# A change to a kernel

A Trainium2 kernel in raw Bass. Each change is traced through the code before it is run; then its result is given, and at the end why.

## The inputs

The reference program's inputs, by name, type and shape:

~~~text
x: float32 [16, 256, 512]
ctx_2048: float32 [16, 256, 512]
g_xattn: float32 [2]
g_ffn: float32 [2]
L0_xattn_ssm_kernel: float32 [32, 512]
L0_xattn_D: float32 [32]
L0_ffn_sim_matrix: float32 [512, 32]
L0_ffn_gates: float32 [32]
L0_ffn_w_q: float32 [32, 64, 512]
L0_ffn_w_k: float32 [32, 64, 512]
L0_ffn_w_v: float32 [32, 64, 512]
L0_ffn_o_weights: float32 [32, 64, 512]
L1_ffn_w_router: float32 [512, 8]
L1_ffn_w_fc: float32 [8, 512, 512]
L1_ffn_w_proj: float32 [8, 512, 512]
~~~

## The kernel

This version passes the check below. Parts that the changes do not touch are left out, as marked.

~~~python
import numpy as np
from contextlib import ExitStack
import concourse.bass as bass
from concourse import mybir
F32 = mybir.dt.float32
F32R = mybir.dt.float32r
I32 = mybir.dt.int32
U32 = mybir.dt.uint32
ALU = mybir.AluOpType
ACT = mybir.ActivationFunctionType
AX = mybir.AxisListType
P = 128
B, T, C = 16, 256, 512
TH = T // P
# ... lines 15 to 20 left out
E0, EH = 32, 64
HQ, HR = 4, EH // 4
# ... lines 23 to 25 left out
UNITS = B * TH
# ... lines 27 to 29 left out
FALLBACK = E0 // 2
EPS = 1e-5
FMAX = float(np.finfo(np.float32).max)
def ap(view, offset, dims):
    return bass.AP(view.tensor, view.offset + offset, [list(view.ap[0])] + [list(d) for d in dims])
class Chain:
    def __init__(self, sem, eng):
        self.sem, self.eng, self.n = sem, eng, 0
    def inc(self, instruction):
        instruction.then_inc(self.sem, 1)
        self.n += 1
        return self.n
    def wait(self, count=None):
        self.eng.wait_ge(self.sem, self.n if count is None else count)
    def link(self, instruction):
        self.inc(instruction)
        self.wait()
    def restart(self):
        self.wait()
        self.eng.sem_clear(self.sem)
# ... lines 50 to 55 left out
def stats_steps(dve, chain, rows, stats, mv, ready=None):
    seen = {}
    def look(n):
        if ready:
            ready(n)
        seen[n] = chain.inc(dve.bn_stats(stats[:, n, :], rows[n]))
    def close(n):
        chain.wait(seen[n])
        chain.inc(dve.bn_aggr(mv[:, n, :], stats[:, n, :]))
    return [lambda n=n, f=f: f(n) for f in (look, close) for n in range(len(rows))]
def scale_steps(dve, chain, var, std, work, rstd, eps=EPS, mean=None, shift=None):
    last = []
    def then(op):
        if last:
            chain.wait(last[-1])
        last.append(chain.inc(op()))
    ops = [
        lambda: dve.reciprocal(rstd, std),
        lambda: dve.scalar_tensor_tensor(work, var, eps, rstd, ALU.add, ALU.mult),
        lambda: dve.tensor_tensor(work, work, rstd, ALU.mult),
        lambda: dve.tensor_scalar(work, work, -0.5, 1.5, ALU.mult, ALU.add),
        lambda: dve.tensor_tensor(rstd, rstd, work, ALU.mult)]
    if mean is not None:
        ops.append(lambda: dve.scalar_tensor_tensor(shift, mean, -1.0, rstd, ALU.mult, ALU.mult))
# ... lines 80 to 102 left out
def _build(nc, a, out, whole):
    def sem(name, ctx=whole):
        return ctx.enter_context(nc.semaphore(name))
    def sb(ctx, name, shape, dt=F32):
        return ctx.enter_context(nc.sbuf_tensor(name, shape, dt))[:]
    def pb(ctx, name, shape, dt=F32):
        return ctx.enter_context(nc.psum_tensor(name, shape, dt))[:]
# ... lines 110 to 118 left out
    gates = sb(whole, "gates", [P, 4])
    gates_raw = sb(whole, "gates_raw", [P, 4])
    eps = sb(whole, "eps", [P, 1])
    s_ident = sem("s_ident")
    s_eps = sem("s_eps")
    s_gates = sem("s_gates")
# ... lines 125 to 127 left out
    with ExitStack() as era1:
# ... lines 129 to 135 left out
        with ExitStack() as st:
# ... lines 137 to 141 left out
            rstd = [sb(st, f"rstd_{i}", [P, TH]) for i in range(2)]
# ... lines 143 to 146 left out
            s_x = [sem(f"s_x{i}", st) for i in range(2)]
            s_q, s_tr, s_ev, s_dve, s_mv, s_rs, s_std, s_kp, s_skip, s_kps, s_g = [sem(n, st) for n in (
                "s_q", "s_tr", "s_ev", "s_dve", "s_mv", "s_rs", "s_std", "s_kp", "s_skip", "s_kps", "s_g")]
# ... lines 150 to 167 left out
            def _(dve):
                chain = Chain(s_dve, dve)
# ... lines 170 to 172 left out
                def root(b, u, i):
                    dve.wait_ge(s_std, b + 1)
                    dve.wait_ge(s_q, b + 1)
                    return scale_steps(dve, chain, mv[u][:, :, 1], std[u], work[u], rstd[u], EPS, mv[u][:, :, 0], shift[u])
                def step(k):
# ... lines 178 to 180 left out
                    if k(1):
                        dve.sem_inc(s_mv, 1)
                    if k():
                        dve.sem_inc(s_rs, 1)
# ... lines 185 to 195 left out
            def _(act):
                act.wait_ge(s_eps, 1)
                act.wait_ge(s_g, 16)
                act.activation(gates, gates_raw, ACT.Tanh).then_inc(s_gates, 1)
                def norm(b, u, i):
                    act.wait_ge(s_rs, b + 1)
                    act.wait_ge(s_tr, b + 1)
                    for th, row in enumerate(x_rows(b)):
                        n = act.activation(qt[u][:, th, :], row, ACT.Identity, scale=rstd[u][:, th:th + 1], bias=shift[u][:, th:th + 1])
                    n.then_inc(s_q, 1)
                def root(b, u, i):
                    act.wait_ge(s_mv, b + 1)
                    act.activation(std[u], mv[u][:, :, 1], ACT.Sqrt, bias=eps).then_inc(s_std, 1)
                def keep(b, u, i):
# ... lines 210 to 213 left out
                    e.then_inc(s_ev, 1)
                def step(k):
                    both(k(1), root)
                    both(k(), norm)
# ... lines 218 to 220 left out
            def _(pe):
                pe.wait_ge(s_ident, 2)
                pe.sem_inc(s_tr, 2)
                pe.sem_inc(s_q, 2)
                pe.sem_inc(s_ev, 2)
                with pe.Fori(0, B // 2) as i:
                    for u in range(2):
                        b = 2 * i + u
                        pe.wait_ge(s_q, b + 3)
                        pe.wait_ge(s_ev, b + 1)
# ... lines 231 to 234 left out
        with ExitStack() as st:
# ... lines 236 to 242 left out
            s_kc = [sem(f"s_kc{i}", st) for i in range(2)]
            s_tp = [sem(f"s_tp{i}", st) for i in range(2)]
            s_kv = sem("s_kv", st)
            s_qc = sem("s_qc", st)
            s_y = sem("s_y", st)
            s_tt = sem("s_tt", st)
# ... lines 249 to 251 left out
            s_c, s_kh, s_kl, s_ks = [sem(n + "_2", st) for n in ("s_c", "s_kh", "s_kl", "s_ks")]
            s_dve = sem("s_dve2", st)
# ... lines 254 to 266 left out
            def _(pool):
                pool.sem_inc(s_kv, 4)
                pool.sem_inc(s_kl, 1)
                with pool.Fori(0, H0 // 2) as i:
# ... lines 271 to 284 left out
                    pool.tensor_tensor(kl.bitcast(F32R), ct, kh, ALU.subtract).then_inc(s_kl, 1)
# ... lines 286 to 322 left out
            def _(dve):
                chain = Chain(s_dve, dve)
# ... lines 325 to 327 left out
                def half_head(h, u, half):
# ... lines 329 to 336 left out
                    turned = chain.inc(dve.tensor_tensor(
                        ap(r, 1, [[W, n], [HD0 + 1, D4 - 1], [1, HD0]]), pairs(HD0, [[HD0, D4 - 1], [1, HD0]]),
                        columns(0, [[0, D4 - 1], [1, HD0]]), ALU.mult))
                    chain.inc(dve.tensor_tensor(ap(r, 0, [[W, n], [HD0 + 1, H4]]), pairs(D4 * HD0, [[1, H4]]),
                                                columns(H4, [[1, H4]]), ALU.mult))
                    chain.inc(dve.tensor_tensor(ap(r, 3 * HD0 + H4, [[W, n], [1, H4]]), pairs(D4 * HD0, [[1, H4]]),
# ... lines 343 to 346 left out
                    chain.inc(dve.tensor_tensor(x, pairs(3 * HD0, [[1, HD0]]), ap(r, 3 * HD0, [[W, n], [1, HD0]]), ALU.add))
                    chain.inc(dve.tensor_tensor(pairs(0, [[1, 3 * HD0]]), pairs(0, [[1, 3 * HD0]]),
# ... lines 349 to 352 left out
                    chain.inc(dve.tensor_tensor(ap(QT, h * HSTEP + half * HALFSTEP, [[HD0, n], [1, HD0]]),
                                                pairs(2 * HD0, [[1, HD0]]), x, ALU.add))
                def step(h, u):
                    for half in range(2):
                        half_head(h, u, half)
                        chain.restart()
                        dve.sem_inc(s_tt, 1)
                with dve.Fori(0, H0 // 2) as i:
                    for u in range(2):
                        step(2 * i + u, u)
        SR = sb(era1, "SR", [P, CB, B])
# ... lines 364 to 371 stand in the diff
            HELD = UNITS // 2
            WV = sb(st, "WV", [P, HR, C])
            room = sb(st, "room3", [P, 2 * GR * C])
            WOS = ap(room, 0, [[GR * C, 2], [C, GR], [1, C]])[0:HQ * B]
            WOin = ap(XN, 0, [[C, HR], [1, C]])
            spread = ap(room, 0, [[E0, UNITS], [1, E0]])
            mid = ap(room, 2 * C, [[1, C]])
            junk = ap(room, 3 * C, [[1, C]])
# ... lines 380 to 382 left out
            q = [ap(WV, i * TH * C, [[C, TH], [1, C]]) for i in range(2)]
            qh, ql = ([ap(WV, (2 + 3 * n + i) * TH * C, [[C, TH], [1, C]]) for i in range(3)] for n in range(2))
# ... lines 385 to 390 left out
            rstd = sb(st, "rstd3", [P, UNITS])
            shift = sb(st, "shift3", [P, UNITS])
            gr = sb(st, "gr3", [P, UNITS])
            wsum = sb(st, "wsum3", [P, HR])
            wneg = sb(st, "wneg3", [P, HR])
            ssum = sb(st, "ssum3", [P, 1])
            sim = sb(st, "sim", [P, CB, E0])
            sim2 = sb(st, "sim2", [P, CB, E0])
            sr2 = sb(st, "sr2", [P, CB, B])
            ones = sb(st, "ones4", [P, B])
            later, over, same = (WM[0:B].rearrange("p b k h -> p (b k h)")[:, n * E0 * E0:(n + 1) * E0 * E0]
                                 .rearrange("p (e f) -> p e f", f=E0) for n in range(3))
            eg = sb(st, "eg", [B, E0])
            t = {n: sb(st, n + "_4", [B, E0]) for n in ("esig", "sig", "logits", "gated", "mask", "rank", "z", "e", "rm")}
            nn = sb(st, "nn", [B, E0 + 1])
            ln = sb(st, "ln4", [B, E0 + 1])
            rn = sb(st, "rn", [B, E0 + 1])
            wk = sb(st, "wk", [B, E0 + 1])
            cnt = sb(st, "cnt", [B, 1])
            zmax = sb(st, "zmax", [B, 1])
            zsum = sb(st, "zsum", [B, 1])
            RB = sb(st, "RB", [P, HQ * B])
            pk = [pb(st, f"pk{i}", [P, C]) for i in range(8)]
            px, ph, pS, small = pk[0:3], pk[3:6], pk[6], pk[7]
            p_aff, p_n, p_e, p_rm = small[0:B, 0:E0], small[0:B, 64:65], small[0:B, 128:128 + E0], small[:, 192:192 + B]
            p_srt = small[:, 256:256 + CB * B]
            p_v = [pk[i].rearrange("p (a b) -> p a b", b=64) for i in range(2)]
            p_o = [pk[2 + i][0:HQ * B, :] for i in range(2)]
# ... lines 419 to 429 stand in the diff
            block = st.enter_context(nc.Block())
            CONS = 5 + 1 + HQ
            STEPS = 7
            def row(j):
                return ap(XN, j * ROW, [[1, C]])
            def turned(j):
                b, th = j // TH, j % TH
                base = (b // B8) * HALFSTEP + (b % B8) * HD0 + th * (H0 // TH) * HSTEP
                return ap(QT, base, [[BLKSTEP, CB], [HSTEP, H0 // TH], [1, HD0]])
            def rows_of(b):
                return ap(XN, TH * b * ROW, [[ROW, TH], [1, C]])
            def after(signal, eng, count):
                if count > 0:
                    eng.wait_ge(signal, count)
            @block.sync
# ... lines 445 to 457 stand in the diff
                    sp.wait_ge(s_wa, (n + 1) * GR)
                    for hq in range(HQ):
                        sp.dma_start(WO[:, hq * HR + n * GR:hq * HR + (n + 1) * GR, :],
                                     WOS[hq * B:(hq + 1) * B, n % 2]).then_inc(s_wst[n % 2], 16)
                for n in range(2):
                    sp.wait_ge(s_wst[n], 16 * HQ * HR // GR // 2)
                def load(s):
                    p = ORDER[s]
                    after(s_py, sp, 2 * TH * (s - 3))
# ... lines 467 to 473 stand in the diff
                    load(s)
                sp.wait_ge(s_wp2, HR)
                for b in range(HELD // TH):
                    sp.dma_start(rows_of(b), X1[b].rearrange("(th p) c -> p th c", p=P)).then_inc(s_back, 16)
                for s in range(PAIRSB):
                    for w in range(2):
                        store(2 * s + w)
                    if s + 4 < PAIRSB:
                        load(s + 4)
                for u in range(3):
                    sp.wait_ge(s_st[u], 32 * ((B - u + 2) // 3))
            @block.gpsimd
            def _(pool):
                def take(j):
                    after(s_t1, pool, j - 2)
                    pool.tensor_copy(ot[j % 3].rearrange("p k (h j) -> p k h j", j=HD0), turned(j)).then_inc(s_ot, 1)
                def newton(n, of, lo, hi):
                    steps = Chain(s_rs, pool)
                    steps.n = STEPS * n
                    r, w = guess[:, lo:hi], work[:, lo:hi]
                    pool.wait_ge(s_gs, 2 * n + 2)
                    steps.link(pool.tensor_scalar(w, mv[of][:, lo:hi, 1], EPS, None, ALU.add))
                    steps.link(pool.tensor_tensor(w, w, r, ALU.mult))
                    steps.link(pool.tensor_tensor(w, w, r, ALU.mult))
                    steps.link(pool.tensor_scalar(w, w, -0.5, 1.5, ALU.mult, ALU.add))
# ... lines 499 to 513 stand in the diff
                    pool.wait_ge(s_qh, n + 1)
                    after(s_st[n % 3], pool, 32 * (n // 3))
                    pool.tensor_tensor(ql[n % 3].bitcast(F32R), q[n % 2], qh[n % 3], ALU.subtract).then_inc(s_ql, 1)
                for j in range(3):
                    take(j)
                pool.memset(spread, 0.0).then_inc(s_con, 1)
                pool.memset(member, 0.0).then_inc(s_con, 1)
                pool.memset(ones, 1.0).then_inc(s_con, 1)
                pool.memset(RB, 0.0).then_inc(s_con, 1)
                pool.memset(later, 1.0).then_inc(s_con, 1)
                pool.wait_ge(s_con, 5)
                for g in range(HQ):
                    rows = member[g * E0:(g + 1) * E0, :]
                    pool.affine_select(out=rows, in_=rows, compare_op=ALU.not_equal, fill=1.0, base=g // 2,
                                       pattern=[[-1, B]], channel_multiplier=2).then_inc(s_con, 1)
# ... lines 529 to 548 stand in the diff
                    pe.wait_ge(s_ot, j + 1)
                    after(s_x1, pe, j - 2)
                    for k in range(CB):
                        m = pe.transpose(px[j % 3][:, k * P:(k + 1) * P], ot[j % 3][:, k, :], ident)
                    m.then_inc(s_t1, 1)
                def forth(j):
                    pe.wait_ge(s_x1, j + 1)
                    after(s_ev, pe, j - 2)
                    for k in range(CB):
                        m = pe.transpose(ph[j % 3][:, k * P:(k + 1) * P], ap(XN, j * ROW + k * P, [[1, P]]), ident)
# ... lines 559 to 565 stand in the diff
                    m.then_inc(s_srm, 1)
                def inner(s):
                    p = ORDER[s]
                    after(s_cb, pe, s - 1)
                    for k in range(CB):
                        for w in range(2):
                            b = 2 * p + w
                            m = pe.matmul(pc[s % 2][w * EH:(w + 1) * EH, 0:T].rearrange("p (h j) -> p h j", j=HD0),
                                          WM[:, b, k, :], columns_of(b, k), start=(k == 0), stop=(k == CB - 1))
                            if k == CB - 1:
                                m.then_inc(s_pc, 1)
                def outer(s):
                    pe.wait_ge(s_cb, s + 1)
                    pe.wait_ge(s_w[s % 4], 16 * (s // 4) + 16)
                    for th in range(TH):
                        n = TH * s + th
                        after(s_x1, pe, UNITS + 2 * (n - 2))
                        for w in range(2):
                            pe.matmul(py[n % 3][w], cb[s % 2][w * EH:(w + 1) * EH, th * P:(th + 1) * P],
                                      wo[s % 4][w * EH:(w + 1) * EH, :], start=True, stop=True).then_inc(s_py, 1)
                back(0)
                back(1)
                pe.wait_ge(s_e0, 1)
                pe.wait_ge(s_con, 5)
                for k in range(CB):
                    m = pe.matmul(p_e, ones, sim2[:, k, :], start=(k == 0), stop=(k == CB - 1))
                m.then_inc(s_pe, 1)
                for j in range(UNITS):
# ... lines 594 to 602 stand in the diff
                m.then_inc(s_pe, 1)
                pe.wait_ge(s_sr, 1)
                for k in range(CB):
                    pe.matmul(p_aff, SR[:, k, :], sim[:, k, :], start=(k == 0), stop=(k == CB - 1))
                for k in range(CB):
                    m = pe.matmul(p_n, sr2[:, k, :], ones[:, 0:1], start=(k == 0), stop=(k == CB - 1))
                m.then_inc(s_pe, 1)
                pe.wait_ge(s_rm, 1)
                for g in range(HQ):
                    m = pe.matmul(p_rm[g * E0:(g + 1) * E0, :], t["rm"], ident[0:B, 0:B], start=True, stop=True)
                m.then_inc(s_pe, 1)
                pe.wait_ge(s_rb, 1)
                pe.wait_ge(s_act, 1 + 2 * HR)
                pe.wait_ge(s_wo, 16 * HQ)
                pe.wait_ge(s_ev, UNITS)
                for r in range(HR):
                    if r >= 2:
                        pe.wait_ge(s_wa, r - 1)
                    pe.matmul(p_o[r % 2], RB, WOin[:, r, :], start=True, stop=True).then_inc(s_wp2, 1)
                for r in range(HR):
                    if r >= 4 and r % 2 == 0:
                        pe.wait_ge(s_wd, r - 2)
                    for k in range(CB):
                        m = pe.matmul(p_v[r // 2 % 2][:, 4 * (r % 2) + k, :], WV[:, r, k * P:(k + 1) * P], RB, start=True, stop=True)
                    if r % 2:
                        m.then_inc(s_wp, 1)
                pe.wait_ge(s_wd, HR)
                inner(0)
                inner(1)
                pe.wait_ge(s_wa, HR)
                for s in range(PAIRSB):
                    outer(s)
                    if s + 2 < PAIRSB:
                        inner(s + 2)
            @block.vector
            def _(dve):
                chain = Chain(s_dve, dve)
                def early():
                    dve.wait_ge(s_in4, 32)
                    dve.tensor_tensor(sim2, sim, sim, ALU.mult).then_inc(s_e0, 1)
                    dve.wait_ge(s_act, 1)
                    chain.link(dve.tensor_scalar(t["sig"], t["esig"], 1.0, None, ALU.add))
                    chain.link(dve.reciprocal(t["sig"], t["sig"]))
                def sums(n, of, source, scale, j, ready, count):
                    def add(n):
                        dve.wait_ge(ready, count(n))
                        if of and j(n) < HELD:
                            dve.wait_ge(s_back, 16 * (HELD // TH))
                        dve.scalar_tensor_tensor(row(j(n)), source(n), scale(n), row(j(n)), ALU.mult, ALU.add).then_inc(s_x1, 1)
                    def look(n):
                        m = of * UNITS + n
                        dve.wait_ge(s_x1, m + 1)
                        after(s_mv, dve, m - 2)
                        dve.bn_stats(st6[m % 3], row(j(n))).then_inc(s_bn, 1)
                    def close(n):
                        m = of * UNITS + n
                        dve.wait_ge(s_bn, m + 1)
                        dve.bn_aggr(mv[of][:, n, :], st6[m % 3]).then_inc(s_mv, 1)
                    if n < UNITS:
                        add(n)
                    if 0 <= n - 1 < UNITS:
                        look(n - 1)
                    if 0 <= n - 2 < UNITS:
                        close(n - 2)
                early()
                for n in range(UNITS + 2):
# ... lines 669 to 675 stand in the diff
                dve.wait_ge(s_ctr, 2)
                dve.tensor_scalar(mid, pS, ssum, 1.0 / T, ALU.subtract, ALU.mult).then_inc(s_ctr, 1)
                dve.wait_ge(s_pe, 2)
                chain.link(dve.tensor_copy(SR.rearrange("p k b -> p (k b)"), p_srt))
                chain.link(dve.tensor_tensor(sr2, SR, SR, ALU.mult))
                dve.sem_inc(s_sr, 1)
                dve.wait_ge(s_pe, 3)
                chain.link(dve.tensor_copy(nn[:, E0:], p_n))
                dve.sem_inc(s_sr, 1)
                dve.wait_ge(s_act, 3 + 2 * HR)
# ... lines 686 to 689 left out
                chain.link(dve.scalar_tensor_tensor(t["logits"], p_aff, rn[:, E0:], rn[:, 0:E0], ALU.mult, ALU.mult))
                chain.link(dve.tensor_tensor(t["logits"], t["logits"], t["sig"], ALU.subtract))
                chain.inc(dve.tensor_scalar(t["gated"], t["logits"], 0.0, None, ALU.max))
# ... lines 693 to 695 left out
                dve.wait_ge(s_con, CONS)
                mine = ap(t["logits"], 0, [[1, E0], [0, E0]])
                other = ap(t["logits"], 0, [[0, E0], [1, E0]])
                chain.inc(dve.tensor_tensor(over, other, mine, ALU.is_gt))
# ... lines 700 to 705 left out
                chain.inc(dve.tensor_tensor(t["gated"], t["gated"], t["mask"], ALU.mult))
# ... lines 707 to 709 left out
                dve.sem_inc(s_sr, 1)
                dve.wait_ge(s_act, 4 + 2 * HR)
                chain.link(dve.reciprocal(zsum, zsum))
                dve.scalar_tensor_tensor(t["rm"], t["e"], zsum, t["mask"], ALU.mult, ALU.mult).then_inc(s_rm, 1)
                dve.wait_ge(s_pe, 4)
                for g in range(HQ):
                    chain.inc(dve.tensor_copy(RB[g * E0:(g + 1) * E0, g * B:(g + 1) * B], p_rm[g * E0:(g + 1) * E0, :]))
                chain.wait()
                dve.sem_inc(s_rb, 1)
                for r in range(HR):
                    dve.wait_ge(s_wp, r // 2 + 1)
                    dve.tensor_copy(ap(WM, r, [[EH, CB], [HR, HQ], [CB * EH, B]]),
                                    p_v[r // 2 % 2][:, 4 * (r % 2):4 * (r % 2) + 4, :].rearrange("p k (q b) -> p k q b", q=HQ)
                                    ).then_inc(s_wd, 1)
# ... lines 724 to 729 stand in the diff
                def keep(j):
                    act.wait_ge(s_t2, j + 1)
                    act.activation(turned(j), ph[j % 3].rearrange("p (k h j) -> p k h j", k=CB, j=HD0), ACT.Copy).then_inc(s_ev, 1)
                def weights(n):
# ... lines 734 to 740 stand in the diff
                            act.activation(wneg, wsum, ACT.Copy, scale=-1.0 / C).then_inc(s_e0, 1)
                            act.wait_ge(s_e0, 2)
                        act.activation(WV[:, r, :], WV[:, r, :], ACT.Identity, bias=wneg[:, r:r + 1]).then_inc(s_act, 1)
                def roots(n, of, lo, hi):
                    act.wait_ge(s_mv, of * UNITS + hi)
                    act.activation(lnv[:, lo:hi], mv[of][:, lo:hi, 1], ACT.Ln, bias=eps).then_inc(s_gs, 1)
                    act.wait_ge(s_gs, 2 * n + 1)
                    act.activation(guess[:, lo:hi], lnv[:, lo:hi], ACT.Exp, scale=-0.5).then_inc(s_gs, 1)
                act.wait_ge(s_in4, 32)
# ... lines 750 to 759 stand in the diff
                act.activation(rn, ln, ACT.Exp, scale=-0.5).then_inc(s_act, 1)
                act.wait_ge(s_sr, 3)
                act.activation(t["e"], t["z"], ACT.Exp, bias=zmax, accum_out=zsum).then_inc(s_act, 1)
                for r in range(HR):
                    act.wait_ge(s_wp2, r + 1)
                    n = r // GR
                    if r % GR == 0 and n >= 2:
                        act.wait_ge(s_wst[n % 2], 16 * HQ * (n // 2))
                    act.activation(WOS[:, n % 2, r % GR, :], p_o[r % 2], ACT.Copy).then_inc(s_wa, 1)
                def hidden(s):
                    act.wait_ge(s_pc, 2 * s + 2)
                    after(s_py, act, 2 * TH * (s - 1))
# ... lines 772 to 778 stand in the diff
                        e = act.activation(q[n % 2][:, th, :], row(TH * b + th), ACT.Identity,
                                           scale=rstd[:, at:at + 1], bias=shift[:, at:at + 1])
                    e.then_inc(s_q, 1)
                    act.wait_ge(s_q, n + 1)
                    after(s_st[n % 3], act, 32 * (n // 3))
# ... lines 784 to 795 stand in the diff
                                         for n, w in (("mv", 2), ("rstd", 1), ("shift", 1), ("work", 1), ("guess", 1), ("lnv", 1)))
    pad = sb(whole, "pad", [P, ROW])
    numi = sb(whole, "numi7", [P, UNITS + 2], I32)
    ids = sb(whole, "ids7", [P, UNITS + 2])
    earlier = sb(whole, "earlier7", [P, P])
    every = sb(whole, "every7", [P, P])
    upto = sb(whole, "upto7", [P, E1, E1])
    power = sb(whole, "power7", [P, E1])
    base = sb(whole, "base7", [P, E1])
    run = [sb(whole, f"run7{i}", [P, E1]) for i in range(2)]
    s_con = sem("s_con")
    s_root = sem("s_root")
    s_rs = sem("s_rs6")
    s_norm = sem("s_norm")
    s_ids = sem("s_ids")
    CONSTANTS = 9 + 2 * E1 + 2
    with ExitStack() as st:
# ... lines 813 to 820 left out
        low = [sb(st, f"low{i}", [P, CB, NH]) for i in range(2)]
# ... lines 822 to 827 left out
        s_ld = [sem(f"s_ld{i}", st) for i in range(4)]
        s_v = [sem(f"s_v{i}", st) for i in range(4)]
        s_st = [sem(f"s_st6{i}", st) for i in range(4)]
        (s_c, s_one, s_a, s_red, s_sp, s_b, s_exp, s_md, s_add, s_sum, s_av, s_ln, s_inv, s_att, s_x3, s_go, s_bn, s_mv) = [
            sem(n + "_6", st) for n in ("s_c", "s_one", "s_a", "s_red", "s_sp", "s_b", "s_exp", "s_md", "s_add", "s_sum",
                                        "s_av", "s_ln", "s_inv", "s_att", "s_x3", "s_go", "s_bn", "s_mv")]
# ... lines 834 to 870 left out
        def _(sp):
# ... lines 872 to 877 left out
            def store(j, u):
                sp.wait_ge(s_x3, j + 1)
                sp.dma_start(X3[j], ap(XN, j * ROW, [[1, C]])).then_inc(s_st[u], 16)
# ... lines 881 to 906 left out
            for u in range(TRIP):
                sp.wait_ge(s_st[u], 16 * UNITS // TRIP)
        @block.gpsimd
        def _(pool):
            pool.memset(ones, 1.0).then_inc(s_one, 1)
            for u in range(4):
                pool.wait_ge(s_one, u + 1)
                pool.memset(ks[u][NS:P], 1.0).then_inc(s_one, 1)
            pool.wait_ge(s_one, 5)
            def constants():
                chain = Chain(s_con, pool)
# ... lines 918 to 933 left out
            def refine(j, u):
# ... lines 935 to 937 left out
                pool.tensor_scalar(work[u], mv[u][:, 1:2], EPS, r, ALU.add, ALU.mult).then_inc(s_rs, 1)
                pool.wait_ge(s_rs, 4 * j + 1)
                pool.sem_inc(s_go, 1)
                pool.tensor_scalar(work[u], work[u], r, -0.5, ALU.mult, ALU.mult).then_inc(s_rs, 1)
                pool.wait_ge(s_rs, 4 * j + 2)
                pool.sem_inc(s_go, 1)
                pool.tensor_scalar(rstd[u], work[u], 1.5, r, ALU.add, ALU.mult).then_inc(s_rs, 1)
                pool.wait_ge(s_rs, 4 * j + 3)
                pool.sem_inc(s_go, 1)
                pool.tensor_scalar(shift[u], mv[u][:, 0:1], rstd[u], -1.0, ALU.mult, ALU.mult).then_inc(s_rs, 1)
                pool.wait_ge(s_rs, 4 * j + 4)
            def halves(j, u):
# ... lines 950 to 952 left out
                pool.tensor_copy(split[:, :, 0:NH].bitcast(F32R), low[u % 2]).then_inc(s_sp, 1)
                pool.wait_ge(s_sp, 2 * j + 1)
                pool.tensor_tensor(split[:, :, NH:].bitcast(F32R), low[u % 2], split[:, :, 0:NH], ALU.subtract).then_inc(s_sp, 1)
# ... lines 956 to 986 left out
        def _(pe):
# ... lines 988 to 1040 left out
            def body(j, i, u):
                before = following(j, i, u, -1)
                for beat in range(TILES):
# ... lines 1044 to 1047 left out
                        wait(pe, s_exp, made(j, TURN - 2))
                        maxima(j + 1, bank(u, TURN))
                    second(j, u, beat // NH, beat % NH)
                    if beat not in (2, 5, TURN, 13):
                        score(*ahead(j, i, u, beat))
                    if exists(j - 1):
                        finish(*before, beat)
                    if beat == 13:
# ... lines 1056 to 1065 stand in the diff
            for beat in range(TILES):
                finish(UNITS - 1, UNITS // TRIP - 1, TRIP - 1, beat)
        @block.scalar
        def _(act):
            act.preload_act_table_set("natural_log_exp_and_others")
            def keep(j, rows, count):
                act.wait_ge(s_b, count)
                if not isinstance(j, int) or j > 0:
                    act.wait_ge(s_md, 32 * j)
# ... lines 1075 to 1083 left out
            def root(j, u, n):
                if n == 0:
                    act.wait_ge(s_mv, j + 1)
# ... lines 1087 to 1090 left out
            def norm(j, i, u):
                act.wait_ge(s_rs, 4 * j + 4)
                act.wait_ge(s_st[u], 16 * i + 16)
                row = ap(XN, j * ROW, [[1, C]])
                act.activation(row, row, ACT.Identity, scale=rstd[u], bias=shift[u]).then_inc(s_norm, 1)
            def body(j, i, u):
                for s in range(CB):
# ... lines 1098 to 1102 left out
                    for h in range(NH):
# ... lines 1104 to 1110 left out
                        if NH * s + h == 7 and exists(j - 4):
                            norm(j - 4, i - 1, u)
# ... lines 1113 to 1122 left out
            norm(UNITS - 4, UNITS // TRIP - 1, 0)
            for u in range(1, TRIP):
                for n in range(2):
                    root(UNITS - TRIP + u, u, n)
                norm(UNITS - TRIP + u, UNITS // TRIP - 1, u)
        @block.vector
        def _(dve):
            def reduce(j, i, u, n):
# ... lines 1131 to 1136 left out
                dve.tensor_reduce(ap(low[u % 2], t % CB * NH + t // CB, [[NH, 2], [1, 1]]), pA[n % 2], op=ALU.max, axis=AX.X, negate=True).then_inc(s_red, 1)
            def scale(j, u):
# ... lines 1139 to 1141 left out
                dve.scalar_tensor_tensor(att, pO[u % 2], gates[:, 1:2], inv, ALU.mult, ALU.mult).then_inc(s_att, 1)
            def measure(j, u):
                dve.wait_ge(s_x3, j + 1)
                dve.bn_stats(stats6[:, u % 2, :], ap(XN, j * ROW, [[1, C]])).then_inc(s_bn, 1)
                dve.wait_ge(s_bn, 2 * j + 1)
                dve.sem_inc(s_go, 1)
                dve.bn_aggr(mv[u], stats6[:, u % 2, :]).then_inc(s_bn, 1)
                dve.wait_ge(s_bn, 2 * j + 2)
                dve.sem_inc(s_mv, 1)
# ... lines 1151 to 1166 left out
    with ExitStack() as era3:
# ... lines 1168 to 1172 left out
        s_wf = sem("s_wf", era3)
        s_wp = sem("s_wp9", era3)
        with ExitStack() as st:
# ... lines 1176 to 1204 left out
            (s_wr, s_pad, s_junk, s_t, s_ev, s_l, s_lg, s_gap, s_e2, s_took, s_pos, s_slot,
             s_w, s_sc, s_dve, s_cnt, s_tab, s_col, s_row, s_tail, s_end) = [
                sem(n + "_7", st) for n in ("s_wr", "s_pad", "s_junk", "s_t", "s_ev",
                                            "s_l", "s_lg", "s_gap", "s_e2", "s_took", "s_pos", "s_slot", "s_w", "s_sc",
                                            "s_dve", "s_cnt", "s_tab", "s_col", "s_row", "s_tail", "s_end")]
# ... lines 1210 to 1213 left out
            def _(sp):
# ... lines 1215 to 1221 left out
                for e in range(E1):
                    sp.dma_start(WP[:, e], a["w_proj"][e].rearrange("(k p) c -> p k c", p=P)).then_inc(s_wp, 16)
# ... lines 1224 to 1241 left out
            def _(act):
                def columns(j):
# ... lines 1244 to 1246 left out
                    act.activation(xT[j % 2], pT[j % 2], ACT.Copy).then_inc(s_ev, 1)
# ... lines 1248 to 1265 left out
            def _(pe):
                pe.wait_ge(s_wr, 16)
                def turn(j):
                    pe.wait_ge(s_norm, j + 1)
                    if j >= 2:
                        pe.wait_ge(s_ev, j - 1)
# ... lines 1272 to 1274 left out
                def route(j):
                    g, n = j // G, j % G
                    pe.wait_ge(s_ev, j + 1)
# ... lines 1278 to 1292 left out
                pe.wait_ge(s_con, CONSTANTS)
# ... lines 1294 to 1311 left out
            def _(dve):
                chain = Chain(s_dve, dve)
                link, inc = chain.link, chain.inc
                def spread(view):
                    return ap(view, 0, [[1, G], [0, E1]])
                levels = ap(power, 0, [[0, G], [1, E1]])
                def pick(g):
                    one, two = which[g % 2][:, 0], which[g % 2][:, 1]
                    first, nextbest = top[g % 2][:, 0], top[g % 2][:, 1]
                    mark = XN[:, G * g:G * g + G, C + 3]
                    dve.wait_ge(s_lg, g + 1)
                    link(dve.tensor_reduce(first, lg[g % 2], op=ALU.max, axis=AX.X))
                    link(dve.tensor_tensor(eq, lg[g % 2], spread(first), ALU.is_equal))
# ... lines 1325 to 1329 left out
                    inc(dve.tensor_tensor(gap[g % 2], nextbest, first, ALU.subtract))
                    link(dve.tensor_tensor(eq, lg2, spread(nextbest), ALU.is_equal))
# ... lines 1332 to 1334 left out
                    link(dve.tensor_tensor(two, eq, spread(pm2), ALU.is_equal))
# ... lines 1336 to 1345 left out
                def settle(g):
# ... lines 1347 to 1354 left out
                    link(dve.tensor_scalar(XN[:, G * g:G * g + G, C + 1], wgt, gates[:, 3:4], None, ALU.mult))
                    link(dve.tensor_tensor(XN[:, G * g:G * g + G, C + 2], XN[:, G * g:G * g + G, C + 1], e2[g % 2], ALU.mult))
                    dve.sem_inc(s_w, 1)
                dve.wait_ge(s_con, CONSTANTS)
                link(dve.tensor_copy(ids, numi))
                inc(dve.tensor_copy(pad[:, C:C + 1], ids[:, UNITS:UNITS + 1]))
# ... lines 1361 to 1370 left out
                inc(dve.tensor_scalar(ENDi, t8["end"][0:1, :], float(ROW), None, ALU.mult))
                link(dve.scalar_tensor_tensor(Ni, t8["end"], float(P - 1), base, ALU.add, ALU.subtract))
# ... lines 1373 to 1376 left out
                inc(dve.tensor_scalar(t8["step"], t8["nt"], -float(P), float(REGION), ALU.mult, ALU.add))
                link(dve.tensor_reduce(t8["incl"], t88, op=ALU.add, axis=AX.X))
                link(dve.tensor_scalar(t8["ge"], t8["incl"], index, None, ALU.is_le))
                inc(dve.tensor_reduce(tab[:, 0:1], t8["ge"], op=ALU.add, axis=AX.X))
                link(dve.tensor_tensor(t8["prod"], t8["ge"], t8["step"], ALU.mult))
                inc(dve.tensor_copy(wide, ap(tab, 0, [[0, P]])))
# ... lines 1383 to 1386 left out
                inc(dve.tensor_scalar(TEi, pTab[0:1, 0, 0:TILES9], float(E1 - 1), float(CB * C), ALU.min, ALU.mult))
                inc(dve.tensor_scalar(FROMi, pTab[0:1, 1, 0:TILES9], float(ROW), None, ALU.mult))
                link(dve.tensor_scalar(TE, pTab[:, 2, 0:TILES9], -1.0, float(E1), ALU.mult, ALU.add))
        with ExitStack() as st:
# ... lines 1391 to 1399 left out
            s_x = [sem(f"s_x9{i}", st) for i in range(2)]
            s_t, s_xT, s_h, s_hr, s_g, s_hT, s_y, s_ys, s_add, s_dve, s_go = [sem(n + "_9", st) for n in (
                "s_t", "s_xT", "s_h", "s_hr", "s_g", "s_hT", "s_y", "s_ys", "s_add", "s_dve", "s_go")]
# ... lines 1403 to 1412 left out
            def _(pe):
# ... lines 1414 to 1447 left out
                pe.wait_ge(s_wp, 16 * E1)
# ... lines 1449 to 1471 left out
            def _(dve):
                chain = Chain(s_dve, dve)
                def columns(j, r):
# ... lines 1475 to 1479 left out
                    chain.inc(dve.tensor_copy(idx[r], xs[u][:, C:C + 1]))
                    chain.inc(dve.tensor_scalar(wt[r][:, 0:1], pm, tile, w1, ALU.is_equal, ALU.mult))
                    chain.link(dve.tensor_scalar(wt[r][:, 1:2], pm, tile, w2, ALU.not_equal, ALU.mult))
                    chain.inc(dve.tensor_tensor(wt[r][:, 2:3], wt[r][:, 0:1], wt[r][:, 1:2], ALU.add))
# ... lines 1484 to 1519 left out
def kernel(x, ctx_2048, g_xattn, g_ffn, L0_xattn_ssm_kernel, L0_xattn_D, L0_ffn_sim_matrix, L0_ffn_gates,
# ... lines 1521 to 1527 left out
    laid = {
# ... lines 1529 to 1537 left out
        "w_v": L0_ffn_w_v,
# ... lines 1539 to 1551 left out
~~~

## The check

Each version is built for the chip and then run in the instruction-level simulator with its race detector on. The run must end, and the outputs must be finite and agree with the reference within bounds. A version can fail by a data race, a semaphore race, a deadlock, NaN or inf, wrong values, a read of memory that it has not written, or a refusal by the build. The simulator fills memory that was never written with NaN and refuses most reads of bytes that still belong to an earlier tile.

## Change 1, to the kernel above

~~~diff
--- before.py
+++ after.py
@@ -364,8 +364,8 @@
         WM = sb(era1, "WM", [P, B, CB, EH])
         with ExitStack() as st:
             GR = HR // 4
-            QUAD = 8
-            QUADS = UNITS // QUAD
+            GROUPS3 = [(0, 8), (8, 16), (16, 24), (24, 28), (28, 32)]
+            LAST = len(GROUPS3) - 1
             PAIRSB = B // 2
             ORDER = [n + PAIRSB // 2 for n in range(PAIRSB // 2)] + list(range(PAIRSB // 2))
             ROUND = [2 * (2 * p + w) + th for p in ORDER for th in range(TH) for w in range(2)]
@@ -419,11 +419,11 @@
             pc = pk[4:6]
             py = [pk[6:8], pk[0:2], pk[2:4]]
             (s_con, s_in4, s_wv, s_act, s_e0, s_ot, s_t1, s_x1, s_bn, s_mv, s_t2, s_ev, s_gs, s_rs, s_srm, s_mid, s_ctr, s_dve, s_pe,
-             s_sr, s_rm, s_rb, s_wp, s_wd, s_wp2, s_wa, s_hold, s_wo, s_back, s_pc, s_cb, s_py, s_q, s_qh, s_ql) = [
+             s_sr, s_rm, s_rb, s_wp, s_wd, s_wp2, s_wa, s_hold, s_wo, s_back, s_pc, s_cb, s_py, s_q, s_qh, s_ql, s_qend) = [
                 sem(n + "_3", st) for n in (
                     "s_con", "s_in4", "s_wv", "s_act", "s_e0", "s_ot", "s_t1", "s_x1", "s_bn", "s_mv", "s_t2", "s_ev", "s_gs", "s_rs",
                     "s_srm", "s_mid", "s_ctr", "s_dve", "s_pe", "s_sr", "s_rm", "s_rb", "s_wp", "s_wd", "s_wp2", "s_wa", "s_hold",
-                    "s_wo", "s_back", "s_pc", "s_cb", "s_py", "s_q", "s_qh", "s_ql")]
+                    "s_wo", "s_back", "s_pc", "s_cb", "s_py", "s_q", "s_qh", "s_ql", "s_qend")]
             s_wst = [sem(f"s_wst3{i}", st) for i in range(2)]
             s_w = [sem(f"s_w3{i}", st) for i in range(4)]
             s_st = [sem(f"s_st3{i}", st) for i in range(3)]
@@ -445,13 +445,15 @@
             def _(sp):
                 sp.dma_start(sim, a["sim"].rearrange("(k p) e -> p k e", p=P)).then_inc(s_in4, 16)
                 sp.dma_start(eg, a["eg"].partition_broadcast(B)).then_inc(s_in4, 16)
-                for hq in range(HQ):
-                    sp.dma_start(WV[hq * E0:(hq + 1) * E0], a["w_v"][:, hq * HR:(hq + 1) * HR, :]).then_inc(s_wv, 16)
+                for n in range(HR // GR):
+                    for hq in range(HQ):
+                        sp.dma_start(WV[hq * E0:(hq + 1) * E0, n * GR:(n + 1) * GR, :],
+                                     a["w_v"][:, hq * HR + n * GR:hq * HR + (n + 1) * GR, :]).then_inc(s_wv, 16)
                 for b in range(HELD // TH):
                     sp.wait_ge(s_x1, TH * b + TH)
                     sp.dma_start(X1[b].rearrange("(th p) c -> p th c", p=P), rows_of(b)).then_inc(s_hold, 16)
                 sp.wait_ge(s_hold, 16 * (HELD // TH))
-                sp.wait_ge(s_srm, HELD // QUAD)
+                sp.wait_ge(s_srm, 2)
                 for hq in range(HQ):
                     sp.dma_start(WOin[hq * E0:(hq + 1) * E0], a["w_o"][:, hq * HR:(hq + 1) * HR, :]).then_inc(s_wo, 16)
                 for n in range(HR // GR):
@@ -467,7 +469,10 @@
                     sp.dma_start(wo[s % 4], WO[2 * p:2 * p + 2].rearrange("b h c -> (b h) c")).then_inc(s_w[s % 4], 16)
                 def store(n):
                     b = 2 * ORDER[n // 2] + n % 2
-                    sp.wait_ge(s_ql, n + 1)
+                    if n < B - 1:
+                        sp.wait_ge(s_ql, n + 1)
+                    else:
+                        sp.wait_ge(s_qend, 1)
                     for part, to in ((qh, QH), (ql, QL)):
                         sp.dma_start(to[b].rearrange("(th p) c -> p th c", p=P), part[n % 3]).then_inc(s_st[n % 3], 16)
                 for s in range(4):
@@ -499,15 +504,14 @@
                     steps.link(pool.tensor_tensor(rstd[:, lo:hi], r, w, ALU.mult))
                     return steps
                 def first(q):
-                    lo = QUAD * q
-                    steps = newton(q, 0, lo, lo + QUAD)
-                    i0 = lo // 4
-                    steps.inc(pool.tensor_copy(ap(spread, lo * E0 + i0, [[4 * E0 + 1, QUAD // 4], [E0, 4]]),
-                                               ap(rstd, lo, [[4, QUAD // 4], [1, 4]])))
-                    steps.link(pool.tensor_scalar(gr[:, lo:lo + QUAD], rstd[:, lo:lo + QUAD], gates[:, 2:3], None, ALU.mult))
+                    lo, hi = GROUPS3[q]
+                    steps = newton(q, 0, lo, hi)
+                    steps.inc(pool.tensor_copy(ap(spread, lo * E0 + lo // 4, [[4 * E0 + 1, (hi - lo) // 4], [E0, 4]]),
+                                               ap(rstd, lo, [[4, (hi - lo) // 4], [1, 4]])))
+                    steps.link(pool.tensor_scalar(gr[:, lo:hi], rstd[:, lo:hi], gates[:, 2:3], None, ALU.mult))
                 def next_roots(s):
                     lo = 4 * s
-                    steps = newton(QUADS + s, 1, lo, lo + 4)
+                    steps = newton(LAST + 1 + s, 1, lo, lo + 4)
                     steps.link(pool.tensor_tensor(shift[:, lo:lo + 4], mv[1][:, lo:lo + 4, 0], rstd[:, lo:lo + 4], ALU.mult))
                     steps.link(pool.tensor_scalar(shift[:, lo:lo + 4], shift[:, lo:lo + 4], -1.0, None, ALU.mult))
                 def low(n):
@@ -529,20 +533,22 @@
                     pool.wait_ge(s_con, 6 + g)
                 for j in range(3, UNITS):
                     take(j)
-                    if j % QUAD == 4 and j > QUAD:
-                        first(j // QUAD - 1)
+                    for g, (lo, hi) in enumerate(GROUPS3):
+                        if j == hi + 4:
+                            first(g)
                     if j == 5:
                         pool.wait_ge(s_ot, j + 1)
                         pool.affine_select(out=later, in_=later, compare_op=ALU.is_gt, fill=0.0, base=0,
                                            pattern=[[1, E0], [-1, E0]], channel_multiplier=0).then_inc(s_con, 1)
                         pool.wait_ge(s_con, CONS)
-                first(QUADS - 1)
+                first(LAST - 1)
+                first(LAST)
                 next_roots(0)
                 for s in range(PAIRSB):
                     low(2 * s)
                     if s + 1 < PAIRSB:
                         next_roots(s + 1)
-                    low(2 * s + 1)
+                        low(2 * s + 1)
             @block.tensor
             def _(pe):
                 def back(j):
@@ -559,7 +565,7 @@
                     m.then_inc(s_t2, 1)
                 def means(q):
                     pe.wait_ge(s_rs, STEPS * (q + 1))
-                    for i in range(2 * q, 2 * q + 2):
+                    for i in range(GROUPS3[q][0] // 4, GROUPS3[q][1] // 4):
                         for g in range(4):
                             m = pe.matmul(pS[g * E0:(g + 1) * E0, :], spread[:, 4 * i + g, :], row(4 * i + g),
                                           start=(i == 0), stop=(i == UNITS // 4 - 1))
@@ -594,9 +600,11 @@
                     if j + 2 < UNITS:
                         back(j + 2)
                     forth(j)
-                    if j % QUAD == 4 and j > QUAD:
-                        means(j // QUAD - 1)
-                means(QUADS - 1)
+                    for g, (lo, hi) in enumerate(GROUPS3):
+                        if j == hi + 4:
+                            means(g)
+                means(LAST - 1)
+                means(LAST)
                 pe.wait_ge(s_ctr, 3)
                 for k in range(CB):
                     m = pe.matmul(p_srt[:, k * B:(k + 1) * B], mid[:, k * P:(k + 1) * P], member, start=True, stop=True)
@@ -669,7 +677,7 @@
                     sums(n, 0, lambda n: px[n % 3], lambda n: gates[:, 0:1], lambda n: n, s_t1, lambda n: n + 1)
                 dve.wait_ge(s_pe, 1)
                 chain.link(dve.tensor_copy(nn[:, 0:E0], p_e))
-                dve.wait_ge(s_srm, QUADS)
+                dve.wait_ge(s_srm, LAST + 1)
                 dve.tensor_reduce(ssum, pS, op=ALU.add, axis=AX.X).then_inc(s_ctr, 1)
                 dve.wait_ge(s_ctr, 1)
                 dve.tensor_scalar(ssum, ssum, 1.0 / C, None, ALU.mult).then_inc(s_ctr, 1)
@@ -724,6 +732,9 @@
                 for n in range(UNITS + 2):
                     sums(n, 1, lambda n: py[n // 2 % 3][n % 2], lambda n: gr[:, ROUND[n]:ROUND[n] + 1], lambda n: ROUND[n],
                          s_py, lambda n: 2 * (n // 2) + 2)
+                dve.wait_ge(s_qh, B)
+                dve.wait_ge(s_st[(B - 1) % 3], 32 * ((B - 1) // 3))
+                dve.tensor_tensor(ql[(B - 1) % 3].bitcast(F32R), q[(B - 1) % 2], qh[(B - 1) % 3], ALU.subtract).then_inc(s_qend, 1)
             @block.scalar
             def _(act):
                 act.preload_act_table_set("natural_log_exp_and_others")
@@ -734,7 +745,7 @@
                     r = n % HR
                     act.wait_ge(s_act, 1 + n)
                     if n < HR:
-                        act.wait_ge(s_wv, 16 * HQ)
+                        act.wait_ge(s_wv, 16 * HQ * (r // GR + 1))
                         act.activation(junk, WV[:, r, :], ACT.Copy, accum_out=wsum[:, r:r + 1]).then_inc(s_act, 1)
                     else:
                         if n == HR:
@@ -750,10 +761,14 @@
                 act.activation(t["esig"], eg, ACT.Exp, scale=-1.0).then_inc(s_act, 1)
                 for j in range(UNITS):
                     keep(j)
-                    if j % QUAD == 1 and j > QUAD:
-                        roots(j // QUAD - 1, 0, QUAD * (j // QUAD - 1), QUAD * (j // QUAD))
-                    weights(j)
-                roots(QUADS - 1, 0, UNITS - QUAD, UNITS)
+                    for g, (lo, hi) in enumerate(GROUPS3):
+                        if j == hi + 1:
+                            roots(g, 0, lo, hi)
+                    if j >= 4:
+                        weights(j - 4)
+                roots(LAST, 0, *GROUPS3[LAST])
+                for n in range(UNITS - 4, UNITS):
+                    weights(n)
                 act.wait_ge(s_sr, 2)
                 act.activation(ln, nn, ACT.Ln).then_inc(s_act, 1)
                 act.wait_ge(s_act, 2 + 2 * HR)
@@ -772,7 +787,7 @@
                     act.activation(cb[s % 2], pc[s % 2][:, 0:T], ACT.Copy).then_inc(s_cb, 1)
                 def norm(n):
                     b = 2 * ORDER[n // 2] + n % 2
-                    act.wait_ge(s_rs, STEPS * (QUADS + n // 2 + 1))
+                    act.wait_ge(s_rs, STEPS * (LAST + 1 + n // 2 + 1))
                     after(s_ql, act, n - 1)
                     for th in range(TH):
                         at = 4 * (n // 2) + 2 * th + n % 2
@@ -784,12 +799,14 @@
                     act.activation(qh[n % 3].bitcast(F32R), q[n % 2], ACT.Copy).then_inc(s_qh, 1)
                 hidden(0)
                 hidden(1)
+                roots(LAST + 1, 1, 0, 4)
                 for s in range(PAIRSB):
                     if s + 2 < PAIRSB:
                         hidden(s + 2)
-                    roots(QUADS + s, 1, 4 * s, 4 * s + 4)
-                    for w in range(2):
-                        norm(2 * s + w)
+                    norm(2 * s)
+                    if s + 1 < PAIRSB:
+                        roots(LAST + 2 + s, 1, 4 * s + 4, 4 * s + 8)
+                    norm(2 * s + 1)
     X3 = out["out"][0:B * T].rearrange("(u p) c -> u p c", p=P)
     stats6 = sb(whole, "stats6", [P, 2, 6])
     mv, rstd, shift, work, guess, lnv = ([sb(whole, f"{n}6_{u}", [P, w]) for u in range(4)]
@@ -1056,10 +1073,10 @@
                         values(j, i, u, 0)
                     if beat == 15:
                         values(j, i, u, 1)
-            pe.wait_ge(s_one, 5)
             for t in range(TILES):
                 score(0, 0, 0, t)
             maxima(0, pB[1])
+            pe.wait_ge(s_one, 5)
             for t in range(2 * LEAD):
                 score(1, 0, 1, t)
             unit_loop(pe, body)
~~~

### Trace

1. The hunks, in order.
 - QUAD/QUADS become GROUPS3 (8, 8, 8, 4, 4) and LAST = 4.
 - A semaphore s_qend is added.
 - The w_v load into WV is cut from 4 DMAs to 16, all on s_wv, and the s_srm wait becomes the literal 2.
 - store(15) waits on s_qend.
 - first, next_roots and the pool loop use GROUPS3; low(15) leaves the pool.
 - means and the PE loop use GROUPS3.
 - DVE waits s_srm for 5 and computes ql for n = 15.
 - weights waits on s_wv per group of GR rows.
 - The ACT loop delays weights by 4, and roots use GROUPS3.
 - norm's s_rs count uses LAST + 1; second-phase roots run one pair ahead.
 - In the later phase, `pe.wait_ge(s_one, 5)` moves below score(0, ...) and maxima(0, ...).

2. Group geometry. UNITS = 32, HR = 16, GR = 4, HQ = 4, B = 16, PAIRSB = 8. means takes i in 0..1, 2..3, 4..5, then 6, then 7: all eight once, with start at i = 0 and stop at i = 7. The spread copy for (24, 28) begins at 24·32 + 6 with counts [1, 4], and (28, 32) at 28·32 + 7. These are the diagonal places that the old pair covered.

3. Are the first-phase triggers consistent? `if j == hi + 4` fires at 12, 20 and 28 for groups 0 to 2. Group 3 would need j = 32, so it and group 4 run after the loop on both pool and PE. ACT fires roots at 9, 17, 25 and 29, then `roots(LAST, 0, *GROUPS3[LAST])`. At j = 29, s_mv must reach 28; DVE closes unit 27 after add(29), which needs s_t1 = 30. PE issues back(29) at j = 27, before means(2) at j = 28. Its input take(29) follows the pool's first(2), fed by ACT's j = 25. No cycle appears.

4. Counts. first makes seven increments, matching STEPS = 7 (four printed newton links, an rstd link, a copy and a gr link). next_roots adds two to newton's five. First-phase calls use n = 0..4, second-phase n = 5..12. norm(0) waits 7·6 = 42, the end of newton 5. s_srm reaches 5, as DVE asks. The sync wait for 2 covers units 0..15, exactly HELD, before WOin overwrites those XN rows.

5. Does roots one pair ahead deadlock? Before the loop, `roots(LAST + 1, 1, 0, 4)` needs s_mv = 36. close(3) follows add(5), which needs s_py = 6: the first half of outer(1), fed by hidden(1), already issued. At trip s, roots need mv through 4s + 7, so add(4s + 9) and s_py = 4s + 10. That is the first half of outer(s + 2), fed by hidden(s + 2) at the top of that trip. At s = 6 hidden(8) does not exist, but neither does pair 8: add stops at 31 and the loop runs to UNITS + 2, so the closes drain. The loads also suffice, since load(s + 2) was issued earlier.

6. Pool against ACT. Pool runs low(2s), next_roots(s+1), low(2s+1); ACT runs norm(2s), roots for s+1, norm(2s+1). low(2s) needs norm(2s), which needs next_roots(s). next_roots(s+1) needs ACT's roots after norm(2s). norm(2s+1) waits s_ql ≥ 2s, supplied by earlier low calls. The order is consistent.

7. The moved low(15). DVE waits s_qh = 16. ACT waited s_q for n before writing qh, so q[1] and qh[0] are both complete. The old user of ql[0] is n = 12; five stores on s_st[0] make 160, and DVE waits 32·5 = 160. All operands are in SBUF. store(15) waits `s_qend, 1`, while store(14) waits s_ql = 15, the pool's final count. That closes the fresh DVE access.

8. The w_v load. Sync issues n = 0..3, and in each hq = 0..3:
 `sp.dma_start(WV[hq * E0:(hq + 1) * E0, n * GR:(n + 1) * GR, :], ...).then_inc(s_wv, 16)`.
 That is 16 DMAs and 256 in total, with no wait between them. weights now asks `act.wait_ge(s_wv, 16 * HQ * (r // GR + 1))`: 64 for rows 0..3, 128 for 4..7, 192 for 8..11, 256 for 12..15. Can 64 arrive without group 0 having landed?

9. Run it for row 0. After the sixteen issues, the four DMAs of n = 0 and the twelve of n = 1..3 all add to the same counter. The Trainium skill on DMA states that completion is not FIFO per issuing engine, that engines finish independently, and that two in-flight DMAs sharing one semaphore can let a threshold pass before the earlier one has landed. It asks for one semaphore per in-flight slot. Hence 64 may consist of three quarters of n = 0 plus increments of n = 1. ACT would then read `WV[:, 0, :]` while part of it is still in flight.

10. Does another line order them? The waits before weights(0) are on s_act, s_t2 and s_in4. s_in4 covers only sim and eg, and none involves the w_v completions. Delaying weights by four units gives time, not order. The old code waited `16 * HQ` with exactly four DMAs, the whole total, so only all four could meet it. Now only 256, for rows 12..15, is a whole-total wait. Elsewhere in the block in-flight transfers get separate semaphores: s_w[s % 4], s_st[n % 3], s_wst[n % 2]. Nothing closes this; 64, 128 and 192 can each be met by different increments.

11. Delayed weights: s_act still runs 1..33 in order, with the last four calls after roots(LAST) and before ACT's `s_sr, 2` wait. PE's `1 + 2 * HR` remains valid. junk is written only by ACT before WOS reuses its place.

12. The moved s_one wait guards ones and ks[u][NS:P]. Whether score or maxima reads them stands in left-out lines, so this stays undecided.

13. Ranking. The group arithmetic, roots lead and DVE finish hold up. The partial waits on s_wv are ambiguous on every build, and ACT meets the first at j = 4. The bytes read could also be called racing, but the cause is a threshold that increments of different DMAs can satisfy. The forecast is a semaphore race on s_wv; the remaining chance of a pass rests on the simulator treating same-queue DMAs as completing in order.

Verdict before the run: it fails with a semaphore race (chance of passing: 17 in 100).

### Result

The version failed with a semaphore race.

~~~text
SemaphoreRace: Activation (I-2587) waits for semaphore $131 s_wv_3 >= 64, which can be met by SP (I-859) (incremented it to 16), SP (I-860) (incremented it to 32), SP (I-861) (incremented it to 48), SP (I-862) (incremented it to 64) and also by SP (I-871) (incremented it to 208), SP (I-872) (incremented it to 224), SP (I-873) (incremented it to 240), SP (I-874) (incremented it to 256): on hardware the wait may pass after either.
~~~

## Trying a fix

Steps 8 to 10 found this fault. Activation's `s_wv_3 >= 64` is the group-0 wait in `weights`; the message has it met by SP I-859 to I-862 (16 to 64), or also by I-871 to I-874 (208 to 256), the last of the sixteen loads. Each group needs its own count.

~~~diff
--- before.py
+++ after.py
@@ -419,10 +419,11 @@
             pc = pk[4:6]
             py = [pk[6:8], pk[0:2], pk[2:4]]
-            (s_con, s_in4, s_wv, s_act, s_e0, s_ot, s_t1, s_x1, s_bn, s_mv, s_t2, s_ev, s_gs, s_rs, s_srm, s_mid, s_ctr, s_dve, s_pe,
+            (s_con, s_in4, s_act, s_e0, s_ot, s_t1, s_x1, s_bn, s_mv, s_t2, s_ev, s_gs, s_rs, s_srm, s_mid, s_ctr, s_dve, s_pe,
              s_sr, s_rm, s_rb, s_wp, s_wd, s_wp2, s_wa, s_hold, s_wo, s_back, s_pc, s_cb, s_py, s_q, s_qh, s_ql, s_qend) = [
                 sem(n + "_3", st) for n in (
-                    "s_con", "s_in4", "s_wv", "s_act", "s_e0", "s_ot", "s_t1", "s_x1", "s_bn", "s_mv", "s_t2", "s_ev", "s_gs", "s_rs",
+                    "s_con", "s_in4", "s_act", "s_e0", "s_ot", "s_t1", "s_x1", "s_bn", "s_mv", "s_t2", "s_ev", "s_gs", "s_rs",
                     "s_srm", "s_mid", "s_ctr", "s_dve", "s_pe", "s_sr", "s_rm", "s_rb", "s_wp", "s_wd", "s_wp2", "s_wa", "s_hold",
                     "s_wo", "s_back", "s_pc", "s_cb", "s_py", "s_q", "s_qh", "s_ql", "s_qend")]
+            s_wv = [sem(f"s_wv3{i}", st) for i in range(HR // GR)]
             s_wst = [sem(f"s_wst3{i}", st) for i in range(2)]
             s_w = [sem(f"s_w3{i}", st) for i in range(4)]
@@ -449,5 +450,5 @@
                     for hq in range(HQ):
                         sp.dma_start(WV[hq * E0:(hq + 1) * E0, n * GR:(n + 1) * GR, :],
-                                     a["w_v"][:, hq * HR + n * GR:hq * HR + (n + 1) * GR, :]).then_inc(s_wv, 16)
+                                     a["w_v"][:, hq * HR + n * GR:hq * HR + (n + 1) * GR, :]).then_inc(s_wv[n], 16)
                 for b in range(HELD // TH):
                     sp.wait_ge(s_x1, TH * b + TH)
@@ -746,5 +747,5 @@
                     act.wait_ge(s_act, 1 + n)
                     if n < HR:
-                        act.wait_ge(s_wv, 16 * HQ * (r // GR + 1))
+                        act.wait_ge(s_wv[r // GR], 16 * HQ)
                         act.activation(junk, WV[:, r, :], ACT.Copy, accum_out=wsum[:, r:r + 1]).then_inc(s_act, 1)
                     else:
~~~

Each `s_wv[n]` receives exactly four DMAs, 64 in all, so `16 * HQ` is its whole total and no load of another group can meet it. The split loads and their early start stay. Three more semaphores are taken; numbered near 131 with about 45 in this block, they likely stay below 256. What remains is a fault hidden behind the first, chiefly the moved `s_one` wait, whose readers stand in left-out lines. Chance of passing: 82 in 100.

The patched version passed the check.

The pass confirms that four counters, each waited for at its whole 64, close the fault; the patched version was not run on a chip. The patch cures rather than quiets: all sixteen loads still go out with no wait between them, and only the awaited group gates a row. The forecast's doubts, the semaphore total and the moved `s_one` wait, did not stop this run, which tested no hunk alone. No printed line needs the same repair.

## Why change 1 failed

The deciding rule is on the Trainium skill's DMA page: completion is not FIFO per issuing engine, and DMAs in flight that share a semaphore can fill each other's count. Before the change, exactly four DMAs fed the wait for `16 * HQ`, so only all four could meet it.

A run on a chip could be harmed: that page reports stale data on trn2 from such sharing, so ACT could sum stale `WV` rows into `wsum`.

The trace in hindsight. The forecast was right, and by the true cause; steps 8 to 10 decided it. The message adds that increments as late as group n = 3 can meet the first threshold, where step 9 used n = 1 as its example. Two side remarks are wrong, without effect on the forecast. Step 4 calls 42 the end of newton 5; newton 5 ends at 40, and 42 is the end of `next_roots(0)`, which adds two links. Step 10 says too broadly that transfers elsewhere in the block get separate semaphores: `s_in4`, `s_hold`, `s_wo` and `s_back` are each shared by several DMAs, but each is waited for only at its whole total.

Step 13's doubt, whether the simulator treats same-queue DMAs as completing in order, is settled for this wait: its race detector does not take their increments on `s_wv` as landing in order. Step 12 rested on left-out lines. The patched version keeps that moved `s_one` wait, and also the new groups, the roots lead and the DVE finish, so the check accepts them together.

To carry over. When several DMAs share a semaphore and a wait asks for less than their whole total, check each increment that the wait does not count. It is safe if it is ordered after the wait, or after the increments that the wait counts. If it is ordered after neither, the threshold does not prove that the counted pieces have landed; give each awaited group its own semaphore, or add the missing order.
